# Filler matmuls on the Tensor engine in the attention trips that have no preparation work left

A Trainium2 kernel in raw Bass, reviewed for correctness before it was run.

## The reference

~~~python
import numpy as np
import jax
import jax.numpy as jnp
def _softmax(x, axis=-1):
    return jax.nn.softmax(x, axis=axis)
def _gelu(x):
    return jax.nn.gelu(x, approximate=True)
def _silu(x):
    return jax.nn.silu(x)
def _sigmoid(x):
    return jax.nn.sigmoid(x)
def _layernorm(x, axis=-1, eps=1e-05):
    m = jnp.mean(x, axis=axis, keepdims=True)
    v = jnp.var(x, axis=axis, keepdims=True)
    return (x - m) / jnp.sqrt(v + eps)
def _scatter_add(tgt, idx, src, axis=0):
    return tgt.at[idx].add(src)
def _segment_sum(src, seg, n):
    return jax.ops.segment_sum(src, seg, n)
kernel_name = 'mk_macaron_d1_jaxref_r4_2dcbd9'
def setup_inputs(seed: int=0):
    np.random.seed(seed)
    _w = jnp.asarray
    def _L0_attn_setup():
        import jax, jax.numpy as jnp
        import numpy as np
        B, S, E, H, KVH = (2, 256, 512, 16, 4)
        D = E // H
        RATIO = H // KVH
        NEG = -1e+30
        EPS = 1e-08
        LAM_INIT = 0.8 - 0.6 * float(np.exp(-0.3 * 0))
        def _rope(t):
            d2 = t.shape[-1]
            theta = 1.0 / 10000.0 ** (jnp.arange(0, d2, 2, dtype=jnp.float32) / d2)
            ang = jnp.arange(t.shape[1], dtype=jnp.float32)[:, None] * theta[None, :]
            cos = jnp.cos(ang)[None, :, None, :]
            sin = jnp.sin(ang)[None, :, None, :]
            tr = t.reshape(*t.shape[:-1], d2 // 2, 2)
            re, im = (tr[..., 0], tr[..., 1])
            out = jnp.stack([re * cos - im * sin, re * sin + im * cos], axis=-1)
            return out.reshape(t.shape)
        key = jax.random.key(seed)
        ks = jax.random.split(key, 10)
        sc = 0.02
        return {'x': jax.random.normal(ks[0], (B, S, E), jnp.float32), 'Wq': jax.random.normal(ks[1], (E, 2 * H * D), jnp.float32) * sc, 'Wk': jax.random.normal(ks[2], (E, 2 * KVH * D), jnp.float32) * sc, 'Wv': jax.random.normal(ks[3], (E, KVH * D), jnp.float32) * sc, 'Wo': jax.random.normal(ks[4], (E, E), jnp.float32) * sc, 'lq1': jax.random.normal(ks[5], (H, D), jnp.float32) * 0.1, 'lq2': jax.random.normal(ks[6], (H, D), jnp.float32) * 0.1, 'lk1': jax.random.normal(ks[7], (H, D), jnp.float32) * 0.1, 'lk2': jax.random.normal(ks[8], (H, D), jnp.float32) * 0.1, 'rms_w': jnp.ones((D,), jnp.float32)}
    _L0_attn_in = _L0_attn_setup()
    def _L0_ffn_setup():
        import jax, jax.numpy as jnp
        import numpy as np
        NUM_EXPERTS = 16
        C = 1.0
        key = jax.random.key(seed)
        k1, k2, k3 = jax.random.split(key, 3)
        b, s, h = (4, 512, 512)
        return {'x': jax.random.normal(k1, (b, s, h), dtype=jnp.float32), 'router_w': jax.random.normal(k2, (h, NUM_EXPERTS), dtype=jnp.float32) * 0.02, 'router_b': jnp.zeros((NUM_EXPERTS,), dtype=jnp.float32), 'expert_w': jax.random.normal(k3, (h, h), dtype=jnp.float32) * 0.02, 'expert_b': jnp.zeros((h,), dtype=jnp.float32)}
    _L0_ffn_in = _L0_ffn_setup()
    _d = {'L0_attn_x': _L0_attn_in['x'], 'L0_attn_Wq': _L0_attn_in['Wq'], 'L0_attn_Wk': _L0_attn_in['Wk'], 'L0_attn_Wv': _L0_attn_in['Wv'], 'L0_attn_Wo': _L0_attn_in['Wo'], 'L0_attn_lq1': _L0_attn_in['lq1'], 'L0_attn_lq2': _L0_attn_in['lq2'], 'L0_attn_lk1': _L0_attn_in['lk1'], 'L0_attn_lk2': _L0_attn_in['lk2'], 'L0_attn_rms_w': _L0_attn_in['rms_w'], 'L0_ffn_router_w': _L0_ffn_in['router_w'], 'L0_ffn_router_b': _L0_ffn_in['router_b'], 'L0_ffn_expert_w': _L0_ffn_in['expert_w'], 'L0_ffn_expert_b': _L0_ffn_in['expert_b']}
    _x0 = _d['L0_attn_x']
    _d['L0_attn_x'] = jax.random.normal(jax.random.fold_in(jax.random.key(seed), 1), (8, 512, 512), dtype=_x0.dtype)
    del _x0
    return _d
def reference(L0_attn_x, L0_attn_Wq, L0_attn_Wk, L0_attn_Wv, L0_attn_Wo, L0_attn_lq1, L0_attn_lq2, L0_attn_lk1, L0_attn_lk2, L0_attn_rms_w, L0_ffn_router_w, L0_ffn_router_b, L0_ffn_expert_w, L0_ffn_expert_b):
    def _L0_attn_ref(x, Wq, Wk, Wv, Wo, lq1, lq2, lk1, lk2, rms_w):
        import jax, jax.numpy as jnp
        import numpy as np
        B, S, E, H, KVH = (2, 256, 512, 16, 4)
        D = E // H
        RATIO = H // KVH
        NEG = -1e+30
        EPS = 1e-08
        LAM_INIT = 0.8 - 0.6 * float(np.exp(-0.3 * 0))
        def _rope(t):
            d2 = t.shape[-1]
            theta = 1.0 / 10000.0 ** (jnp.arange(0, d2, 2, dtype=jnp.float32) / d2)
            ang = jnp.arange(t.shape[1], dtype=jnp.float32)[:, None] * theta[None, :]
            cos = jnp.cos(ang)[None, :, None, :]
            sin = jnp.sin(ang)[None, :, None, :]
            tr = t.reshape(*t.shape[:-1], d2 // 2, 2)
            re, im = (tr[..., 0], tr[..., 1])
            out = jnp.stack([re * cos - im * sin, re * sin + im * cos], axis=-1)
            return out.reshape(t.shape)
        b, s, _ = x.shape
        q = (x @ Wq).reshape(b, s, H, 2 * D)
        k = (x @ Wk).reshape(b, s, KVH, 2 * D)
        v = (x @ Wv).reshape(b, s, KVH, D)
        q = _rope(q)
        k = _rope(k)
        k = jnp.repeat(k, RATIO, axis=2)
        v = jnp.repeat(v, RATIO, axis=2)
        qd = q.reshape(b, s, H, 2, D)
        kd = k.reshape(b, s, H, 2, D)
        energy = jnp.einsum('bqhad,bkhad->bahqk', qd, kd)
        causal = jnp.triu(jnp.ones((s, s), dtype=bool), 1)
        energy = jnp.where(causal, NEG, energy)
        scores = jax.nn.softmax(energy / np.sqrt(D), axis=-1)
        lam = (jnp.exp(jnp.sum(lq1 * lk1, -1)) - jnp.exp(jnp.sum(lq2 * lk2, -1)) + LAM_INIT)[None, :, None, None]
        diff = scores[:, 0] - lam * scores[:, 1]
        diff = jnp.where(causal, NEG, diff)
        diff = jax.nn.softmax(diff, axis=-1)
        att = jnp.einsum('bhqv,bvhd->bqhd', diff, v)
        att = att * jax.lax.rsqrt(jnp.mean(att * att, axis=-1, keepdims=True) + EPS) * rms_w
        att = att * (1.0 - LAM_INIT)
        return att.reshape(b, s, E) @ Wo
    def _L0_ffn_ref(x, router_w, router_b, expert_w, expert_b):
        import jax, jax.numpy as jnp
        import numpy as np
        NUM_EXPERTS = 16
        C = 1.0
        b, s, h = x.shape
        bs = b * s
        k = min(int(bs * C / NUM_EXPERTS), bs)
        xf = x.reshape(bs, h)
        logits = xf @ router_w + router_b
        S = jax.nn.softmax(logits, axis=-1)
        G, idx = jax.lax.top_k(S.T, k)
        tokens = xf[idx]
        out = jnp.einsum('ekh,hd->ekd', tokens, expert_w) + expert_b
        weighted = G[..., None] * out
        y = jnp.zeros((bs, h), dtype=x.dtype).at[idx.reshape(-1)].add(weighted.reshape(-1, h))
        return y.reshape(b, s, h)
    x = L0_attn_x
    x = x + 0.5 * _L0_ffn_ref(_layernorm(x, axis=-1), L0_ffn_router_w, L0_ffn_router_b, L0_ffn_expert_w, L0_ffn_expert_b)
    x = x + _L0_attn_ref(_layernorm(x, axis=-1), L0_attn_Wq, L0_attn_Wk, L0_attn_Wv, L0_attn_Wo, L0_attn_lq1, L0_attn_lq2, L0_attn_lk1, L0_attn_lk2, L0_attn_rms_w)
    x = x + 0.5 * _L0_ffn_ref(_layernorm(x, axis=-1), L0_ffn_router_w, L0_ffn_router_b, L0_ffn_expert_w, L0_ffn_expert_b)
    return x
_drawn_inputs = setup_inputs
def setup_inputs(seed=0):
    import zlib
    import numpy as np
    out = dict(_drawn_inputs(seed))
    spreads = {'L0_attn_rms_w': (1.0, 0.2), 'L0_ffn_router_b': (0.0, 0.8), 'L0_ffn_expert_b': (0.0, 0.1)}
    factors = {'L0_attn_Wq': 8.0,
     'L0_attn_Wk': 8.0,
     'L0_attn_lq1': 8.0,
     'L0_attn_lq2': 8.0,
     'L0_attn_lk1': 8.0,
     'L0_attn_lk2': 8.0}
    for name, (base, spread) in spreads.items():
        noise = np.random.default_rng([zlib.crc32(name.encode()), seed]).standard_normal(out[name].shape)
        drawn = base * np.exp(spread * noise) if base else spread * noise
        out[name] = jnp.asarray(drawn.astype(out[name].dtype))
    for name, factor in factors.items():
        out[name] = (out[name] * factor).astype(out[name].dtype)
    return out
~~~

## The kernel before

This version passed the check below.

Parts that the change does not touch are left out, as marked.

~~~python
from contextlib import ExitStack
import numpy as np
import concourse.bass as bass
from concourse import mybir
ALU = mybir.AluOpType
ACT = mybir.ActivationFunctionType
F32 = mybir.dt.float32
F16 = mybir.dt.float16
BF16 = mybir.dt.bfloat16
I32 = mybir.dt.int32
X = mybir.AxisListType.X
RMAX = bass.bass_isa.ReduceOp.max
ds = bass.ds
P = 128
B, S, E = 8, 512, 512
H, KVH = 16, 4
D = E // H
NT = B * S // P
TB = S // P
KT = E // P
NX = 16
NSEG = P // NX
CAP = B * S // NX
NQ, NK, NV = 2 * H * D, 2 * KVH * D, KVH * D
NQKV = NQ + NK + NV
PAIR = P * (TB + 1)
AHEAD = TB + 1
BEHIND = TB + 1
STEPS = 8
DRAIN = 12
CLOSE = BEHIND - 1
NC = (NQ + NK) // P
CQ = NQ // P
VR = 3
DV = D + 1
LAM_INIT = 0.8 - 0.6 * float(np.exp(-0.3 * 0))
LN_EPS, RMS_EPS, NEG = 1e-5, 1e-8, -1e30
W_EXP = 14
X_SCALE = 2.0 ** 11
R_SCALE = 2.0 ** -20
A_SCALE = 2.0 ** 13
TOP_BIT = 28
CREDIT = 16
C_ID = 0
C_COS = C_ID + P
C_SIN = C_COS + TB * 2 * D
C_MASK = C_SIN + TB * 2 * D
C_LOW = C_MASK + P
C_SAME = C_LOW + P
C_SEG = C_SAME + P
C_END = C_SEG + NSEG
SC_E, SC_R, SC_Q, SC_O = range(4)
# ... lines 53 to 105 left out
def run_bodies(eng, attention, side, ahead, prologue, closing):
    def body(K, tau, pi, pairs=True, more=True, slots=3 * STEPS):
        known = {}
        for j in range(STEPS):
# ... lines 110 to 130 left out
def program(nc, x, wqkv, wo, we, wr, lams, rms, rb, eb, consts, out, x1_d, x2_d, y2_d):
    top = ExitStack()
    def maker(ctx):
        def sb(name, shape, dt=F32):
            return ctx.enter_context(nc.sbuf_tensor(name, shape, dt))
        def ps(name, shape, dt=F32):
            return ctx.enter_context(nc.psum_tensor(name, shape, dt))
        def sem(name):
            return ctx.enter_context(nc.semaphore(name))
        return sb, ps, sem
    with top:
# ... lines 142 to 168 left out
        def x1_at(u, n=1):
            at = (u + NT // 2) % NT
            return hall[:, at:at + n, :]
        def three(eng, acc, a_hi, a_lo, b_hi, b_lo, first=True, last=True, ks=range(KT)):
            for k in ks:
                eng.matmul(acc, a_hi(k), b_hi(k), start=first and k == 0, stop=False)
# ... lines 175 to 177 left out
        class Choice:
            PRE, PER, ITER = 10, 8, TOP_BIT // 2 + 1
            READY = 14
            def __init__(self, ctx, tag, bank, source):
                sb_, _, sem_ = maker(ctx)
                self.bank, self.source = bank, source
# ... lines 184 to 312 left out
            def tensor(self, pe, fill=lambda i: None):
# ... lines 314 to 321 left out
                for i in range(self.ITER):
# ... lines 323 to 329 left out
                    pe.matmul(self.bank(1)[:, 2:3], self.minus, self.cnt[:, 2:3], start=False, stop=True,
                              skip_group_check=True).then_inc(self.t, 1)
                    fill(i)
                end = self.decided(self.ITER - 1)
                pe.wait_ge(self.v, end + 1)
                pe.matmul(self.bank(1)[:, 0:1], self.same, self.cnt[:, 0:1], start=True, stop=True).then_inc(self.t, 1)
                fill(self.ITER)
                pe.wait_ge(self.v, end + 6)
                pe.matmul(self.bank(1)[:, 0:1], self.same, self.cnt[:, 0:1], start=True, stop=True)
                pe.matmul(self.bank(1)[:, 1:2], self.lower, self.cnt[:, 1:2], start=True, stop=True).then_inc(self.t, 1)
                fill(self.ITER + 1)
                pe.wait_ge(self.v, end + 12)
# ... lines 342 to 345 left out
        with ExitStack() as ctx:
# ... lines 347 to 374 left out
            B_AT, M_AT, E_AT, Q_AT, O_AT = 9, 12, 13, 17, 28
# ... lines 376 to 407 left out
            HALF = NQKV // 2
            slots = xn[:, :, :].rearrange("p t e -> p (t e)")
            wq_t, wo_t = (w.rearrange("(k p) n -> p k n", p=P) for w in (wqkv, wo))
            PIECES = 2 * KT + 2
# ... lines 412 to 419 left out
            LAG = 6
            EARLY = 10
            FIRST = 11
# ... lines 423 to 460 left out
            def _(dve):
# ... lines 462 to 488 left out
                def casts():
                    dve.wait_ge(cst_in, 16)
                    dve.wait_ge(mask_in, 16)
                    dve.tensor_copy(ident_b[:, :], ident).then_inc(consts_done, 1)
                    dve.tensor_copy(ident_h[:, :], ident).then_inc(consts_done, 1)
                    dve.tensor_copy(mask_b[:, :], mask_f).then_inc(consts_done, 1)
                def biggest_first():
                    dve.wait_ge(we_in, 16)
                    dve.wait_ge(wr_in, 16)
                    for i, w in ((SC_R, raw_r[:, :, :]), (SC_E, raw_e)):
                        dve.tensor_reduce(amax[:, 0, i:i + 1], w, mybir.AxisListType.XY, ALU.max,
                                          apply_absolute_value=True).then_inc(amax_done, 1)
                def biggest_q(k):
                    def f():
                        dve.wait_ge(wq_in, 16)
                        dve.tensor_reduce(part[:, 0, k:k + 1], raw_q[:, k, :], X, ALU.max,
                                          apply_absolute_value=True).then_inc(amax_done, 1)
                    return f
                def biggest_o():
                    dve.wait_ge(wo_in, 16)
                    dve.wait_ge(rms_in, 16)
                    dve.tensor_reduce(part[:, 1, 0:1], raw_o, mybir.AxisListType.XY, ALU.max,
                                      apply_absolute_value=True).then_inc(amax_done, 1)
                    link(dve.tensor_scalar(wsc[:, :], rms_s[:, :], 1.0 - LAM_INIT, None, ALU.mult))
                    dve.wait_ge(amax_done, 2 + KT + 1)
                    dve.tensor_reduce(amax[:, 1, 0:1], part[:, 0, :], X, ALU.max).then_inc(amax_done, 1)
                    link(dve.tensor_tensor(part[:, 1, 1:2], part[:, 1, 0:1], wsc[:, :], ALU.mult))
# ... lines 516 to 586 left out
            def _(gp):
# ... lines 588 to 601 left out
                def low_e(k):
                    def f():
                        gp.wait_ge(w_hi, 2 + k)
                        gp.tensor_tensor(we_l[:, k, :], raw_e[:, k, :], we_h[:, k, :], ALU.subtract).then_inc(w_lo, 1)
                    return f
                def bias_row(i):
# ... lines 608 to 633 left out
            def _(ac):
                def high(u):
# ... lines 636 to 638 left out
                    if u == Q_AT:
                        ac.wait_ge(amax_done, 2 + KT)
                    if u == O_AT:
                        ac.wait_ge(amax_done, 2 + KT + 1)
                    if u == B_AT:
                        ac.wait_ge(rows_in, 48)
# ... lines 645 to 655 left out
                def high_e(k):
                    def f():
                        ac.wait_ge(w_up, 2 + k)
                        ac.copy(we_h[:, k, :], raw_e[:, k, :]).then_inc(w_hi, 1)
                    return f
                def lam_exp():
# ... lines 662 to 691 left out
            def _(pe):
                pe.wait_ge(cst_in, 16)
                def turn(u):
# ... lines 695 to 699 left out
                    t.then_inc(xt_done, 1)
                def route(u):
                    if u == 0:
                        pe.wait_ge(w_hi, 1)
                        pe.wait_ge(w_lo, 1)
                    pe.wait_ge(lo_done, u + 1)
                    return three(pe, lg[:, u * NX:(u + 1) * NX], hi_at(u), lo_at(u), lambda k: wr_h[:, k, :],
                                 lambda k: wr_l[:, k, :])
                def expert(u):
                    if u == 0:
                        pe.wait_ge(w_hi, 5)
# ... lines 711 to 717 left out
                    three(pe, acc, hi_at(u), lo_at(u), lambda k: we_h[:, k, :], lambda k: we_l[:, k, :], last=False)
                    pe.matmul(acc, ones_b[:, :], bias_b[:, :], start=False, stop=True).then_inc(expert_done, 1)
                BIASED = 0
                def lam_spread():
                    pe.wait_ge(lam_v, 4)
                    pe.wait_ge(consts_done, 4)
                    pe.matmul(cb[1][:, 0:H], ones_f[:, :], lam_d[:, :], start=True, stop=True).then_inc(lam_t, 1)
                def gather(r):
                    pe.wait_ge(amax_done, (2, 2 + KT + 3)[r])
                    pe.transpose(cb[1][0:2, P:2 * P], amax[:, r, :], ident).then_inc(gathered, 1)
                def over_rows(r):
                    pe.wait_ge(most_done, r + 1)
                    pe.wait_ge(consts_done, 4)
                    pe.matmul(cb[1][:, 0:2], ones_f[0:2, :], most_d[:, r, :], start=True, stop=True).then_inc(gmax_done, 1)
                for u in range(NT + 2):
                    if u < NT:
# ... lines 734 to 758 left out
        with ExitStack() as ctx:
# ... lines 760 to 813 left out
            def p_pair(i):
                return bank[:, i, :].bitcast(F16).rearrange("p (a n) -> p a n", a=2)
            P_X, P_C = 6, (7, 6, 7)
            HEADS, ROWS = slice(0, E), slice(E, 2 * E)
            LAST = NT - CLOSE
# ... lines 819 to 841 left out
            def c_bank(i, q):
                return bank[:, 2 * i + q % 2, :]
            def c_pair(i, q):
                return c_bank(i, q).bitcast(F16).rearrange("p (a n) -> p a n", a=2)
# ... lines 846 to 876 left out
            CHUNKS = ((0, 4), (4, CQ), (CQ, NC))
            HALVES = (range(KT // 2), range(KT // 2, KT))
            blk = ctx.enter_context(nc.Block())
            def tile(f):
                return lambda tau: f(tau, None)
            def flat(ap):
                return ap.rearrange("a p e -> p (a e)")
# ... lines 884 to 890 left out
            def energy(j, i):
                n = P * (tiles(j)[i] + 1)
                short, long = ((2, slice(0, 2)), (1, slice(0, 4, 3)), (0, slice(2, 4)), (3, slice(1, 3)))[j % 4]
                if i == 0:
                    return bank[:, short, 0:2 * n].rearrange("p (a n) -> p a n", a=2)
                return bank[:, long, 0:n]
            @blk.sync
            def _(sp):
# ... lines 899 to 909 left out
                def stack(u, K, source=turned):
                    ring, t = (u >> 2) & 1, u & 3
                    if K is not None:
                        e_done.wait(sp, 3 * pair(K, STEPS - 1) + 2)
                    turned_out.wait(sp, u * 3 + 2, apart_s)
# ... lines 915 to 951 left out
                def finish(K, load_next, again, u):
# ... lines 953 to 957 left out
                    store_y(K - BEHIND)
                    if u is not None:
                        stack(u, K)
                with sp.Fori(BEHIND, NT - AHEAD - 1) as K:
                    finish(K, True, True, K + AHEAD)
                finish(NT - AHEAD - 1, False, True, NT - 1)
                with sp.Fori(NT - AHEAD, NT) as K:
                    finish(K, False, True, None)
                e_done.wait(sp, 3 * pair(NT - 1, STEPS - 1) + 2)
                for q in range(CLOSE):
# ... lines 968 to 987 left out
            def _(dve):
# ... lines 989 to 1033 left out
                def take_head(at):
# ... lines 1035 to 1040 left out
                    dve.tensor_copy(to[:, ds(at.parity, 1), :, ds(h, 1), :].rearrange("p r t h d -> p (r t) (h d)"),
                                    bank[:, 7, 0:TB * DV].rearrange("p (t d) -> p t d", t=TB)).then_inc(att_out.sem, 1)
                def only(want, f):
                    return lambda tau, pi: f((tau, pi)[want]) if (tau, pi)[want] is not None else None
                def prep(f):
                    return only(0, f)
                def post(f):
                    return only(1, f)
                def stats(u):
# ... lines 1050 to 1113 left out
                def rope(n):
                    width = 512 if n < 2 else NK
                    def f(u, pi):
                        if u is None:
                            return
                        if pi is not None:
                            ss_done.wait(dve, pi)
                            dve.wait_ge(y2_st, pi * 16 + 16)
                        proj_done.wait(dve, 3 * u + n)
                        rlo_done.wait(dve, 3 * u + n - 1)
# ... lines 1124 to 1246 left out
                run_bodies(dve,
                           [[(0, row_bias(0)), (0, row_bias(1)), (0, row_bias(2)), (0, row_bias(3)),
                             (1, inv_sums)],
                            [(4, diff_bias(0)), (4, diff_bias(1)), (1, gamma)],
                            [(3, difference(0)), (8, take_head), (3, difference(1))]],
                           {2: [post(head_sums), post(head_mean)], 4: [post(head_norm)], 5: [rope(0)],
                            9: [rope(1)], 11: [post(add), post(stats2), post(aggregate2), post(variance2)],
                            14: [post(normalise2)], 15: [rope(2)], 19: [post(take_logits)]},
                           {17: [stats, aggregate], 19: [variance], 20: [normalise]},
                           prologue,
                           closing)
            @blk.gpsimd
            def _(gp):
# ... lines 1260 to 1276 left out
                def shift(at):
# ... lines 1278 to 1280 left out
                    gp.tensor_scalar(df[j % 4][:, lo:hi], df[j % 4][:, lo:hi], rsum[:, j, 0, 0:1],
                                     dbias[:, j, 0:1], ALU.mult, ALU.add).then_inc(shifted_short.sem, 1)
                def prep(f):
                    return lambda tau, pi: f(tau) if tau is not None else None
                def post(f):
                    return lambda tau, pi: f(pi) if pi is not None else None
                def root(u):
                    ve_done.wait(gp, u)
# ... lines 1289 to 1348 left out
                def low2(u):
                    hi2_done.wait(gp, u)
                    gp.tensor_tensor(split[:, 1, HEADS], xn2[:, :], split[:, 0, HEADS], ALU.subtract)\
                      .then_inc(lo2_done.sem, 1)
                def square(tau, u):
                    if u is None:
                        return
                    att_out.wait(gp, (u >> 2) * H + (H - 1))
                    gp.wait_ge(y2_st, u * 16 + 16)
                    rope_done.wait(gp, 3 * (tau if tau is not None else NT) - 1)
                    raw = att[:, ds(u & 7, 1), :, 0:D].rearrange("p a h d -> p (a h) d")
                    gp.tensor_tensor(asq[:, :].rearrange("p (h d) -> p h d", h=H), raw, raw, ALU.mult)\
# ... lines 1361 to 1381 left out
                run_bodies(gp,
                           [[(5, shift), (2, mask)],
                            [],
                            [(2, scale(0)), (2, scale(1))]],
                           {2: [square], 4: [post(head_root), post(low_heads), prep(rope_add(0))],
                            5: [prep(rope_low(0))], 11: [prep(rope_add(1))], 13: [post(root2)],
                            14: [prep(rope_low(1)), post(low2)], 17: [prep(rope_add(2))],
                            18: [prep(rope_low(2))]},
                           {20: [root], 23: [low]},
                           prologue,
                           closing)
            @blk.scalar
            def _(ac):
# ... lines 1395 to 1414 left out
                def probs(i):
                    def f(at):
                        j = at.j
                        dt_done.wait(ac, at.units(2, i))
                        lo, hi = span(j, i)
                        ac.activation(pr[j % 2][:, lo:hi], bank[:, 6, 0:hi - lo], ACT.Exp).then_inc(prob_done.sem, 1)
                    return f
                def prep(f):
                    return lambda tau, pi: f(tau) if tau is not None else None
                def post(f):
                    return lambda tau, pi: f(pi) if pi is not None else None
                def high(tau):
                    xn_done.wait(ac, tau)
                    rt_done.wait(ac, 3 * tau - 2)
                    ac.copy(split[:, 0, ROWS], xn[:, :]).then_inc(hi_done.sem, 1)
                def rope_high(n):
                    width = 512 if n < 2 else NK
                    def f(tau, pi):
                        if tau is None:
                            return
                        rope_done.wait(ac, 3 * tau + n)
                        rt_done.wait(ac, 3 * (tau - 1) + n)
                        if n == 1:
                            xt_done.wait(ac, tau)
                        if n == 0 and pi is not None:
                            ant_done.wait(ac, pi)
                            xt2_done.wait(ac, pi - 1)
                        ac.copy(split[:, 0, n * 512:n * 512 + width], rot[:, 0:width]).then_inc(rhi_done.sem, 1)
                    return f
                def high_heads(tau, pi):
                    if pi is None:
                        return
                    an_done.wait(ac, pi)
                    rt_done.wait(ac, 3 * (tau if tau is not None else NT) - 3)
                    xt2_done.wait(ac, pi - 1)
                    ac.copy(split[:, 0, HEADS], an[:, :]).then_inc(ah_done.sem, 1)
                def high2(tau, pi):
                    if pi is None:
                        return
                    xn2_done.wait(ac, pi)
                    ant_done.wait(ac, pi)
                    if tau is not None:
                        rt_done.wait(ac, 3 * tau)
                    ac.copy(split[:, 0, HEADS], xn2[:, :]).then_inc(hi2_done.sem, 1)
                def take_x(u):
# ... lines 1460 to 1528 left out
                def values(u):
# ... lines 1530 to 1532 left out
                    ac.activation(vs[:, ds(u % (VR * TB), 1), :, 0:D].rearrange("p a g d -> p (a g) d"),
                                  project_bank(2)[:, NK:NK + NV].rearrange("p (g d) -> p g d", g=KVH),
                                  ACT.Copy, scale=inv[:, SC_Q:SC_Q + 1]).then_inc(v_done.sem, 1)
                def take_y(tau, u):
                    if u is None:
                        return
                    y_done.wait(ac, u)
                    ss_done.wait(ac, u)
                    if tau is not None:
                        rope_done.wait(ac, 3 * tau + 2)
                    ac.wait_ge(y2_st, u * 16 + 16)
                    ac.copy(yb[:, :], post_bank).then_inc(y_out.sem, 1)
# ... lines 1545 to 1564 left out
                    y_done.wait(ac, LAST + q)
                    ss_done.wait(ac, LAST + q)
                    ac.copy(c_y(q), c_bank(3, q)).then_inc(y_out.sem, 1)
                def closing():
                    for q in range(CLOSE):
                        close_square(q)
                    high2(None, LAST - 1)
                    take_x2(LAST - 1)
                    close_high(0)
                    close_take(0)
                    take_y(None, LAST - 1)
                    close_high(1)
                    close_high(2)
                    close_take(1)
                    close_high(3)
                    close_high2(0)
                    close_take(2)
                    close_high2(1)
                    close_take2(0)
                    close_high2(2)
                    close_y(0)
                    close_take(3)
                    close_take2(1)
                    close_high2(3)
                    close_y(1)
                    close_take2(2)
                    close_y(2)
                    close_take2(3)
                    close_y(3)
                run_bodies(ac,
                           [[(7, probs(1)), (0, exps(0))],
                            [(0, exps(1)), (0, exps(2)), (6, probs(0)), (0, exps(3))],
                            [(5, shift)]],
                           {1: [prep(take_x)], 4: [high_heads], 7: [rope_high(0), post(take_heads)],
                            10: [prep(take_chunks(0))], 14: [rope_high(1), high2],
                            16: [post(take_x2), prep(values)], 17: [rope_high(2)], 19: [prep(take_chunks(1))],
                            21: [take_y], 22: [prep(take_chunks(2))]},
                           {20: [high]},
                           prologue,
                           closing)
            @blk.tensor
            def _(pe):
                for s in (xt_done, xt2_done, proj_done, rt_done, e_done, dt_done, av_done, ant_done, o_done,
                          route_done, y_done):
                    s.start(pe)
                def energies(part):
                    def f(at):
                        j = at.j
                        if j == 0 and part == 0:
                            if isinstance(at.K, int) and at.K == 0:
                                turned_out.wait(pe, 3 * AHEAD - 1)
                            for s in (stacked_q, stacked_k):
                                pe.wait_ge(s, (at.batch_tile + TB) * 192 + 16)
                        exp_done.wait(pe, at.units(4, (3 - 8, 0 - 4, 1 - 4)[part]))
                        i = part < 2
                        t = tiles(j)[i]
                        n = P * (t + 1)
                        for a in long_half(j, part):
                            q = qs[0:K3, ds(at.q_slot + (2 * (j // 2) + a), 1), t * P:n]
                            k = ks[0:K3, ds(at.k_slot + a, 1), 0:n]
                            out_e = energy(j, i)[:, a, :]
                            pe.matmul(out_e, q.rearrange("p a n -> p (a n)"), k.rearrange("p a n -> p (a n)"),
                                      start=True, stop=True)
                            mm = pe.matmul(out_e[:, n - P:n], ident_b[:, :], mask_b[:, :], start=False,
                                           stop=True, skip_group_check=True)
                        mm.then_inc(e_done.sem, 1)
                    return f
                def turn_diff(i):
                    def f(at):
                        j = at.j
                        (shifted_short, shifted_long)[i].wait(pe, at.units(1))
                        prob_done.wait(pe, at.units(2, i - 1))
                        lo, hi = span(j, i)
                        for k in range((hi - lo) // P):
                            tr = pe.transpose(bank[:, 6, k * P:(k + 1) * P],
                                              df[j % 4][:, lo + k * P:lo + (k + 1) * P], ident)
                        tr.then_inc(dt_done.sem, 1)
                    return f
                def weigh(i):
                    def f(at):
                        j = at.j
                        prob_done.wait(pe, at.units(2, i))
                        if i == 0 and j == 0:
                            v_done.wait(pe, at.batch_tile + (TB - 1))
                        if i == 0 and j % 2 == 0:
                            att_out.wait(pe, at.heads(j // 2 - 1))
                        ring = vs[:, :, :, :].rearrange("p (r t) g d -> p r t g d", t=TB)
                        t, (lo, _) = tiles(j)[i], span(j, i)
                        for k in range(t + 1):
                            val = ring[:, ds(at.v_ring, 1), k, ds(at.group, 1), :].rearrange("p r g d -> p (r g d)")
                            mm = pe.matmul(bank[:, 7, t * DV:(t + 1) * DV],
                                           pr[j % 2][:, lo + k * P:lo + (k + 1) * P], val,
                                           start=(k == 0), stop=(k == t))
                        if i == 1:
                            mm.then_inc(av_done.sem, 1)
                    return f
                def prep(f):
                    return lambda tau, pi: f(tau) if tau is not None else None
                def post(f):
                    return lambda tau, pi: f(pi) if pi is not None else None
                def turn(pair_, cols, done):
                    for a in range(2):
                        for k in range(KT):
                            tr = pe.transpose(pair_[:, a, k * P:(k + 1) * P],
                                              split[:, a, cols.start + k * P:cols.start + (k + 1) * P], ident_h[:, :])
                    tr.then_inc(done.sem, 1)
                def parts(turned_, w_h, w_l, c0, c1):
                    return (lambda k: turned_[:, 0, k * P:(k + 1) * P], lambda k: turned_[:, 1, k * P:(k + 1) * P],
                            lambda k: w_h[:, k, c0:c1], lambda k: w_l[:, k, c0:c1])
                def turn_x(u):
                    turned_out.wait(pe, 3 * u - 1)
                    lo_done.wait(pe, u)
                    turn(prep_pair, ROWS, xt_done)
                def project(n, half):
                    width = 512 if n < 2 else NK + NV
                    def f(u):
# ... lines 1681 to 1690 left out
                    return f
                def turn_chunks(n):
                    c0, c1 = CHUNKS[n]
                    def f(u):
# ... lines 1695 to 1702 left out
                        for a in range(2):
                            for c in range(c0, c1):
                                tr = pe.transpose(chunk_pair(n)[:, a, (c - c0) * P:(c - c0 + 1) * P],
                                                  split[:, a, c * P:(c + 1) * P], ident_h[:, :])
                        tr.then_inc(rt_done.sem, 1)
                    return f
                def first_turn(u):
# ... lines 1710 to 1712 left out
                    for a in range(2):
                        for k in range(KT):
                            tr = pe.transpose(p_pair(P_X)[:, a, k * P:(k + 1) * P], p_rows[u % 2][:, a, k * P:(k + 1) * P],
                                              ident_h[:, :])
                    tr.then_inc(xt_done.sem, 1)
                def first_project(u, n):
# ... lines 1719 to 1726 left out
                def first_chunks(u, n):
# ... lines 1728 to 1735 left out
                    for a in range(2):
                        for c in range(c0, c1):
                            tr = pe.transpose(p_pair(P_C[n])[:, a, (c - c0) * P:(c - c0 + 1) * P],
                                              p_split[u % 2][:, a, c * P:(c + 1) * P], ident_h[:, :])
                    tr.then_inc(rt_done.sem, 1)
                def prologue():
# ... lines 1742 to 1754 left out
                    first_chunks(AHEAD - 1, 2)
                def turn_heads(u):
                    y_out.wait(pe, u - 1)
                    al_done.wait(pe, u)
                    turn(post_pair, HEADS, ant_done)
                def product_o(half):
                    def f(u):
                        if half == 0:
# ... lines 1763 to 1766 left out
                    return f
                def turn_x2(u):
                    x2_done.wait(pe, u)
                    lo2_done.wait(pe, u)
                    turn(post_pair, HEADS, xt2_done)
                def route(u):
                    xt2_out.wait(pe, u)
                    three(pe, post_bank[:, 0:NX], *parts(xt2, wr_h, wr_l, 0, NX)).then_inc(route_done.sem, 1)
                def expert(half):
                    def f(u):
                        if half == 0:
                            lg_out.wait(pe, u)
                            pe.matmul(post_bank, ones_b[:, :], bias_b[:, :], start=True, stop=False)
                        mm = three(pe, post_bank, *parts(xt2, we_h, we_l, 0, E), first=False, ks=HALVES[half])
                        if half == 1:
                            mm.then_inc(y_done.sem, 1)
                    return f
                def close_turn(pair_, source, done):
                    for a in range(2):
                        for k in range(KT):
                            tr = pe.transpose(pair_[:, a, k * P:(k + 1) * P], source[:, a, k * P:(k + 1) * P], ident_h[:, :])
                    tr.then_inc(done.sem, 1)
                def close_heads(q):
# ... lines 1790 to 1795 left out
                    if q >= 2:
                        x2_done.wait(pe, LAST + q - 2)
                    three(pe, c_bank(1, q), *parts(c_at(q), wo_h, wo_l, 0, E)).then_inc(o_done.sem, 1)
                def close_turn2(q):
                    lo2_done.wait(pe, LAST + q)
                    if q >= 2:
                        lg_out.wait(pe, LAST + q - 2)
                    if q == 1:
                        y_out.wait(pe, LAST - 1)
                    close_turn(c_pair(2, q), c_split2(q), xt2_done)
                def close_expert(q):
                    xt2_out.wait(pe, LAST + q)
                    three(pe, c_bank(2, q)[:, 0:NX], *parts(c_xt2(q), wr_h, wr_l, 0, NX)).then_inc(route_done.sem, 1)
                    if q >= 2:
                        y_out.wait(pe, LAST + q - 2)
                    pe.matmul(c_bank(3, q), ones_b[:, :], bias_b[:, :], start=True, stop=False)
                    three(pe, c_bank(3, q), *parts(c_xt2(q), we_h, we_l, 0, E), first=False).then_inc(y_done.sem, 1)
                def closing():
                    turn_x2(LAST - 1)
                    route(LAST - 1)
                    expert(0)(LAST - 1)
                    expert(1)(LAST - 1)
                    prob_done.wait(pe, 2 * pair(NT - 1, STEPS - 1) + 1)
                    att_out.wait(pe, (NT // TB) * H - 1)
                    close_heads(0)
                    close_o(0)
                    close_heads(1)
                    close_o(1)
                    close_heads(2)
                    close_o(2)
                    close_turn2(0)
                    close_expert(0)
                    close_heads(3)
                    close_o(3)
                    close_turn2(1)
                    close_expert(1)
                    close_turn2(2)
                    close_expert(2)
                    close_turn2(3)
                    close_expert(3)
                run_bodies(pe,
                           [[(7, turn_diff(0))],
                            [(0, energies(0)), (0, energies(1)), (8, weigh(0)), (8, weigh(1)),
                             (0, energies(2)), (7, turn_diff(1))],
                            []],
                           {1: [prep(turn_x)], 4: [prep(project(0, 0))], 6: [prep(project(0, 1))],
                            8: [post(turn_heads), prep(project(1, 0))], 10: [prep(project(1, 1))],
                            11: [post(product_o(0)), post(product_o(1))], 12: [prep(turn_chunks(0))],
                            15: [prep(project(2, 0))], 16: [prep(project(2, 1))], 18: [post(turn_x2)],
                            19: [post(route), prep(turn_chunks(1))], 22: [post(expert(0)), post(expert(1))],
                            23: [prep(turn_chunks(2))]},
                           {},
                           prologue,
                           closing)
        with ExitStack() as ctx:
            sb3, ps3, sem3 = maker(ctx)
            x2a = hall
            y2a = sb3("c_y2", [P, NT, E])
            cb = [ps3(f"ccb{i}", [P, E]) for i in range(2)]
            got = [sem3(f"got{i}") for i in range(8)]
            sent = sem3("sent")
            sum_done = Signal(sem3("sum_done"))
            choice2 = Choice(ctx, "d_", lambda i: cb[i][:, :], logits[:, :, :])
            G = NT // 8
            out_g = out.rearrange("b (t p) e -> b p t e", p=P)
            blk = ctx.enter_context(nc.Block())
            @blk.sync
            def _(sp):
                choice2.sync(sp)
                for g in range(8):
                    sp.dma_start(x2a[:, g * G:(g + 1) * G, :], x2_d[g].rearrange("(t p) e -> p t e", p=P))\
                      .then_inc(got[g], 16)
                    sp.dma_start(y2a[:, g * G:(g + 1) * G, :], y2_d[g].rearrange("(t p) e -> p t e", p=P))\
                      .then_inc(got[g], 16)
                for g in range(8):
                    sum_done.wait(sp, g * G + G - 1)
                    sp.dma_start(out_g[g], x2a[:, g * G:(g + 1) * G, :]).then_inc(sent, 16)
                sp.wait_ge(sent, 16 * 8)
            @blk.vector
            def _(dve):
                sum_done.start(dve)
                choice2.vector(dve)
                for u in range(NT):
                    if u % G == 0:
                        dve.wait_ge(got[u // G], 32)
                    dve.scalar_tensor_tensor(out=x2a[:, u, :], in0=y2a[:, u, :], scalar=cw[:, u:u + 1],
                                             in1=x2a[:, u, :], op0=ALU.mult, op1=ALU.add).then_inc(sum_done.sem, 1)
            @blk.scalar
            def _(ac):
                choice2.scalar(ac)
            @blk.tensor
            def _(pe):
                choice2.tensor(pe)
def constants():
    c = np.zeros((P, C_END), np.float32)
    i = np.arange(P)
# ... lines 1892 to 1905 left out
def kernel(**inputs):
# ... lines 1907 to 1912 left out
    laid = {
# ... lines 1914 to 1920 left out
        "rms": np.tile(a["attn_rms_w"], P // D).reshape(P, 1),
# ... lines 1922 to 1926 left out
    for name, v in laid.items():
        arrays[f"in_{name}"] = np.ascontiguousarray(v)
        args.append(nc.dram_tensor(f"in_{name}", v.shape, mybir.dt.from_np(v.dtype), kind="ExternalInput").ap())
    args.append(nc.dram_tensor("out_0_dram", (B, S, E), F32, kind="ExternalOutput").ap())
    for name in ("x1_dram", "x2_dram", "y2_dram"):
        args.append(nc.dram_tensor(name, (B, S, E), F32, kind="Internal").ap())
# ... lines 1933 to 1936 left out
~~~

## The change

In the last trips of the attention phase no row tile remains to be prepared, so the Tensor engine loses its projection and transpose work and sits idle between attention steps. The change adds `idle(n)`, which issues `n` full-width matmuls of `ident_h` with `we_h` into PSUM bank 4 whenever `tau is None`. They are spread over eight slots of the body so that the array stays busy and its clock stays up. The result is never read, so no semaphore is attached.

~~~diff
--- before.py
+++ after.py
@@ -1606,8 +1606,14 @@
             def _(pe):
                 for s in (xt_done, xt2_done, proj_done, rt_done, e_done, dt_done, av_done, ant_done, o_done,
                           route_done, y_done):
                     s.start(pe)
+                def idle(n):
+                    def f(tau, pi):
+                        if tau is None:
+                            for i in range(n):
+                                pe.matmul(bank[:, 4, :], ident_h[:, :], we_h[:, i % KT, :], start=True, stop=True)
+                    return f
                 def energies(part):
                     def f(at):
                         j = at.j
                         if j == 0 and part == 0:
@@ -1837,14 +1843,15 @@
                            [[(7, turn_diff(0))],
                             [(0, energies(0)), (0, energies(1)), (8, weigh(0)), (8, weigh(1)),
                              (0, energies(2)), (7, turn_diff(1))],
                             []],
-                           {1: [prep(turn_x)], 4: [prep(project(0, 0))], 6: [prep(project(0, 1))],
-                            8: [post(turn_heads), prep(project(1, 0))], 10: [prep(project(1, 1))],
-                            11: [post(product_o(0)), post(product_o(1))], 12: [prep(turn_chunks(0))],
-                            15: [prep(project(2, 0))], 16: [prep(project(2, 1))], 18: [post(turn_x2)],
-                            19: [post(route), prep(turn_chunks(1))], 22: [post(expert(0)), post(expert(1))],
-                            23: [prep(turn_chunks(2))]},
+                           {1: [prep(turn_x)], 2: [idle(4)], 4: [prep(project(0, 0))], 5: [idle(4)],
+                            6: [prep(project(0, 1))], 8: [idle(4), post(turn_heads), prep(project(1, 0))],
+                            10: [prep(project(1, 1))], 11: [idle(4), post(product_o(0)), post(product_o(1))],
+                            12: [prep(turn_chunks(0))], 14: [idle(4)], 15: [prep(project(2, 0))],
+                            16: [prep(project(2, 1))], 17: [idle(4)], 18: [post(turn_x2)],
+                            19: [post(route), prep(turn_chunks(1))], 20: [idle(4)],
+                            22: [post(expert(0)), post(expert(1))], 23: [idle(4), prep(turn_chunks(2))]},
                            {},
                            prologue,
                            closing)
         with ExitStack() as ctx:
~~~

## The check

The check is the build for the chip, then a run in the instruction-level simulator with its race detector on. The run must end, and the outputs must be finite and agree with the reference within bounds. The ways it can end:

A. it passes
B. a data race: two accesses to the same memory (SBUF, PSUM or DRAM) that nothing orders, a PSUM bank conflict among them
C. a semaphore race: a wait that different increments can meet, or an increment or clear that is not ordered with a wait and can change what the wait sees
D. deadlock or hang: instructions wait on each other for ever, whether the build finds the cycle, the simulator stops, or the run times out
E. NaN or inf turns up in an output or on the way
F. wrong values: finite, but they differ from the reference by more than the check allows
G. a read of memory that was never written or still holds another tile's data, or an access out of bounds
H. the build refuses the kernel: no space, an operand or instruction that the hardware rules do not allow, or a check of the builder such as low-precision accumulation
I. the chip stops the program with an error

## The review, before the run

**What is added.** `idle(4)` emits only when `tau is None`. With NT = 32 and AHEAD = 5, that means K = 27 to 31 (`Fori(NT - AHEAD, NT)` on the sync side) and the drain after them. Each call writes all of `bank[:, 4, :]`, with no wait and no increment.

**Checked and found safe**
- Shapes and names: `ident_h` is 128x128, `we_h[:, i % KT, :]` is 128x512, and the output is one full fp32 bank. Other PE code in this block uses all three names.
- Dtypes: `we_h` already multiplies fp16 transposed halves in `expert`, so the pairing looks legal.
- Signature: side entries are called with `(tau, pi)`, as `[square]` and `[high_heads]` are.
- Semaphore counts: no increment is added, so no count shifts.
- Accumulation: each filler is `start=True, stop=True` in its own bank. By the Trainium skill's PSUM page, a starting matmul clears bits only in its own bank. The groups in banks 0–3, 5, 6 and 7 are untouched.
- Post bank: `close_turn2(1)` writes bank 5 and first does `y_out.wait(pe, LAST - 1)`, so `post_bank` is bank 5. `close_turn2(0)` writes bank 4 without such a wait, so the post chain does not use bank 4.
- Closing: bank 4 is next written by `close_turn2(0)`, on the same engine and later in program order.
- `we_h` and `ident_h` are only read in this phase.

**Least trusted: the first filler, slot 2 of K = 27.** Energies take banks 0–3, post takes 5, `turn_diff` takes 6 and `weigh` takes 7. Preparation is therefore left with bank 4. Its last user is `turn_chunks(2)` for tile 31, PE slot 23 of K = 26. The ScalarE reader is `take_chunks(2)`, slot 22 of its own list, which follows PE slot 23 in time.

In a normal trip the next write to this bank is `turn_x`, which begins with `turned_out.wait(pe, 3*u - 1)`. That wait protects the chunk result still being read. At K = 27 `prep(turn_x)` does nothing, so the wait is gone, and `idle` does not replace it.

The other PE waits before slot 2 of K = 27 could order the pair indirectly:
- `stacked_q`/`stacked_k` wait for `(at.batch_tile + TB) * 192 + 16`. With batch_tile = 24 this covers tiles up to 27, not 31.
- `exp_done.wait(pe, at.units(4, (3 - 8, 0 - 4, 1 - 4)[part]))` reaches at most `exps(1)` of (26, 7), in ScalarE slot 22.
- `turn_diff(1)` waits for `probs(0)` of (26, 1), also emitted in ScalarE slot 22, before `exps(3)`.
- `weigh(1)` needs `probs(1)` from slot 21. `att_out` comes from VectorE, whose visible attention waits do not reach past ScalarE slot 22.

Everything depends on whether `run_bodies` emits a slot's attention list before its side list, and that code is not shown. If attention goes first, ScalarE runs `exps(1)`, `exps(2)`, `probs(0)`, `exps(3)`, then `take_chunks(2)`. PE is released by `probs(0)` and can overwrite bank 4 before or during the read.

One line supports attention first. `energies(0)` at K = 0 has its own `turned_out.wait(pe, 3 * AHEAD - 1)`. `turn_x(AHEAD)` in the same slot waits for the same value, so the explicit wait would be redundant if side work came first. If side work does go first, `exps(1)` follows `take_chunks(2)` and the order holds.

Later fillers are covered. Before slot 5, `energies(1)` at slot 4 waits for `exps(0)` of (27, 0), which follows all of K = 26 on ScalarE.

If unordered, the same overlap would also corrupt tile 31's transposed K chunks, but the race detector should report it first.

Chances: A 0.28, B 0.61, C 0.01, D 0.02, E 0.01, F 0.04, G 0.01, H 0.02, I 0.00.

Forecast: B

## The result

The version failed with a data race.

~~~text
PsumBankConflict: PSUM bank conflict (core 0): PE WRITE(bank) and the earlier Activation READ(bank) both use PSUM bank 4, partitions 0-31, and nothing orders them: the earlier instruction is Activation instruction #2002 and engine PE is only synchronized with Activation instructions through #2000. Two engines may not access one 2048-byte PSUM bank within the same 32-partition quadrant at the same time, reads included and whether or not their bytes overlap (here partitions 0-127 on Activation and 0-127 on PE): the bank is one single-ported RAM per partition and the hardware does not arbitrate. On trn2 the NEFF runs to completion and NRT reports TRAINIUM_NC_ERROR_TYPE_PSUM_COLLISION (NRT_EXEC_COMPLETED_WITH_ERR, code 1004), a colliding read can return corrupted data and a colliding Activation or DVE write is mostly dropped; measured for every pairing of a PE write, an Activation read or write and a DVE read or write in one block, clean across quadrants and across banks. Order the two with a semaphore wait, or put them on different banks. (neuron-cc's scheduler fences such pairs, in a pass concourse does not run; Tile serializes the accesses to each PSUM bank.)
Prior Instruction I-7092 : ACT TensorCopy wait:S[stacked_k]>=5968 out=[dt.float16@turned_set+1024:[[2560, 128], [1280, 2], [1, 256]]] in=[dt.float16@bank_set+4096:[[8192, 128], [512, 2], [1, 256]]]  update:S[turned_out]++1
Current Instruction I-10014 :  PE Matmult out=[dt.float32@bank_set+2048:[[4096, 128], [1, 512]]] in=[dt.float16@we_h_set:[[2048, 128], [1, 512]], dt.float16@ident_h_set:[[128, 128], [1, 128]]] start_tensor_calc=True stop_tensor_calc=True tile_size=(128, 128) tile_position=(0, 0) 
~~~

## The repair

A later version passed the same check. Against the failing version:

~~~diff
--- before.py
+++ after.py
@@ -1604,18 +1604,19 @@
                            closing)
             @blk.tensor
             def _(pe):
                 for s in (xt_done, xt2_done, proj_done, rt_done, e_done, dt_done, av_done, ant_done, o_done,
                           route_done, y_done):
                     s.start(pe)
                 def idle(n):
                     def f(tau, pi):
                         if tau is None:
+                            turned_out.wait(pe, 3 * NT - 1)
                             for i in range(n):
                                 pe.matmul(bank[:, 4, :], ident_h[:, :], we_h[:, i % KT, :], start=True, stop=True)
                     return f
                 def energies(part):
                     def f(at):
                         j = at.j
                         if j == 0 and part == 0:
                             if isinstance(at.K, int) and at.K == 0:
                                 turned_out.wait(pe, 3 * AHEAD - 1)
~~~

## Why

**The fault.** The new writes go to PSUM bank 4 without waiting for the last copy out of that bank:

`pe.matmul(bank[:, 4, :], ident_h[:, :], we_h[:, i % KT, :], start=True, stop=True)`

In an ordinary trip, preparation protects the bank. `turn_x` begins with `turned_out.wait(pe, 3 * u - 1)`, so the previous tile's last chunk copy has finished before PE writes `prep_pair`. `idle` runs exactly where `prep(turn_x)` does nothing, `tau is None`, and it brings no wait of its own.

**What the tool names.** The read starts at `bank_set+4096` in fp16, byte 8192, which is bank 4. It writes `turned_set+1024`, two halves of 256 columns. CQ is 8 and NC is 10, so `CHUNKS[2]` starts at column 8 × 128 = 1024 and is 256 wide. This is ScalarE's `take_chunks(2)`, and its update of `turned_out` agrees.

Its wait is `stacked_k` >= 5968 = 31 × 192 + 16. The form `(at.batch_tile + TB) * 192 + 16` in `energies` counts 192 per finished tile. So tiles 0 to 30 are stacked, and this copy handles tile 31, the last.

The PE instruction writes `bank_set+2048` in fp32, also byte 8192, and reads `we_h_set` at offset 0. It is the first matmul (`i` = 0) of an `idle` call.

**Order of events.** Tile 31 is prepared at K = 26, since AHEAD is 5. K = 27 is the first trip with `tau` None, and its first filler sits in slot 2.

By the step lists, the furthest ScalarE point PE has waited for by then comes from `turn_diff(1)` in slot 1. It runs 7 steps late and so needs `probs(0)` of step (26, 1). ScalarE emits that 6 steps late, at step 7 of K = 26, which is slot 22. `exps(3)` follows in the same list, then the side entry `take_chunks(2)`.

That sequence fits "only synchronized with Activation instructions through #2000" and a read at #2002, if `exps(3)`, whose code is not printed, is the single instruction #2001. Nothing makes PE wait for the copy.

Later fillers are ordered: at slot 4, `energies(1)` waits for `exps(0)` of step (27, 0), which ScalarE issues after all of K = 26.

**The repair.** It is one line, `turned_out.wait(pe, 3 * NT - 1)`. With NT = 32 the index is 95 = 3 × 31 + 2, the third chunk copy of tile 31. It is the wait that `turn_x` would have made for a tile 32.

PE now starts no filler until the reported read has completed, so the line cures the conflict and does not merely silence the check. The repaired version passed. The wait repeats in every `idle` call; by the ordering above, the calls after the first do not need it for this read. Nothing else changed.

**Not settled.** The body of `run_bodies` is not printed. That a slot's attention work precedes its side work is inferred from the message and from the distance of two instructions. The tool does not print the trip or slot of the PE instruction; K = 27, slot 2 is the place the counting leaves.

## On a chip

It can do harm on trn2: the Trainium skill's PSUM page says a TensorE write overlapping a ScalarE read in one bank and quadrant is not arbitrated, ends with status 1004 and can give the reader wrong data, and the tool message says the same. By the code, a filler that lands before the copy would also replace the last tile's transposed K chunks with filler products. Whether the two meet in time on a given run is not shown.

## The review in hindsight

The review was right, and it placed the conflict where the tool's message fits. The deciding step was to ask what normally guards the next write to bank 4 and to find it inside the function that is skipped: "At K = 27 `prep(turn_x)` does nothing, so the wait is gone, and `idle` does not replace it."

It then tried other PE waits one by one, though not all of them (not, for instance, those of `turn_diff` on `shifted_short` and `shifted_long`), and stopped at `probs(0)` in ScalarE slot 22. The sequence it gave, `probs(0)`, `exps(3)`, `take_chunks(2)`, fits the gap from #2000 to #2002.

It named the one open premise, whether a slot's attention list precedes its side list. It argued for it from the explicit `turned_out.wait(pe, 3 * AHEAD - 1)` in `energies(0)`, which would be redundant if side work came first. The message bears that reading out.

The treatment of `att_out` is thinner than the rest: "whose visible attention waits do not reach past ScalarE slot 22" gives no count. It did not affect the outcome.

## What to carry to other kernels

When new work runs only in trips where other work is skipped, list the waits that the skipped work carried. Check that a new write to the same bank is ordered after the other engines' last accesses to it, and give it its own wait where nothing else orders it, even if its result is never read. On trn2 a matmul into a PSUM bank and 32-partition quadrant that ScalarE is still reading is a conflict whatever its data is for. Count the boundary trip on its own, because later trips may be ordered by other waits while the first is not.
